# Weight low halves split between the Vector engine and GpSimd, with weight quads and first field couples prepared ahead across passes

A Trainium2 kernel in raw Bass, reviewed for correctness before it was run.

## The reference

~~~python
import numpy as np
import jax
import jax.numpy as jnp
def _softmax(x, axis=-1):
    return jax.nn.softmax(x, axis=axis)
def _gelu(x):
    return jax.nn.gelu(x, approximate=True)
def _silu(x):
    return jax.nn.silu(x)
def _sigmoid(x):
    return jax.nn.sigmoid(x)
def _layernorm(x, axis=-1, eps=1e-05):
    m = jnp.mean(x, axis=axis, keepdims=True)
    v = jnp.var(x, axis=axis, keepdims=True)
    return (x - m) / jnp.sqrt(v + eps)
def _scatter_add(tgt, idx, src, axis=0):
    return tgt.at[idx].add(src)
def _segment_sum(src, seg, n):
    return jax.ops.segment_sum(src, seg, n)
kernel_name = 'mk_dlrm_tower_d1_rec_r8_e760a1'
def setup_inputs(seed: int=0):
    np.random.seed(seed)
    _w = jnp.asarray
    def _rec_inputs():
        import jax
        import jax.numpy as jnp
        _tk = jax.random.key(seed)
        dense_ctx = jax.random.normal(jax.random.fold_in(_tk, 190), (1024, 16), jnp.float32)
        ids = jnp.stack([jax.random.randint(jax.random.fold_in(_tk, 200 + f), (1024,), 0, v, jnp.int32) for f, v in enumerate([1000, 1000, 1000, 12500, 125000, 1250, 1250, 1000, 1250, 1250, 1250, 12500, 1250, 125000, 12500, 12500, 12500, 1250, 1250, 1000, 1250, 12500, 1000, 1250, 1000, 1250, 12500, 125000, 1000, 1250, 1250, 1250])], axis=1)
        tbl_0 = 0.05 * jax.random.normal(jax.random.fold_in(_tk, 500 + 0), (1000, 64), jnp.float32)
        tbl_1 = 0.05 * jax.random.normal(jax.random.fold_in(_tk, 500 + 1), (1000, 64), jnp.float32)
        tbl_2 = 0.05 * jax.random.normal(jax.random.fold_in(_tk, 500 + 2), (1000, 64), jnp.float32)
        tbl_3 = 0.05 * jax.random.normal(jax.random.fold_in(_tk, 500 + 3), (12500, 64), jnp.float32)
        tbl_4 = 0.05 * jax.random.normal(jax.random.fold_in(_tk, 500 + 4), (125000, 64), jnp.float32)
        tbl_5 = 0.05 * jax.random.normal(jax.random.fold_in(_tk, 500 + 5), (1250, 64), jnp.float32)
        tbl_6 = 0.05 * jax.random.normal(jax.random.fold_in(_tk, 500 + 6), (1250, 64), jnp.float32)
        tbl_7 = 0.05 * jax.random.normal(jax.random.fold_in(_tk, 500 + 7), (1000, 64), jnp.float32)
        tbl_8 = 0.05 * jax.random.normal(jax.random.fold_in(_tk, 500 + 8), (1250, 64), jnp.float32)
        tbl_9 = 0.05 * jax.random.normal(jax.random.fold_in(_tk, 500 + 9), (1250, 64), jnp.float32)
        tbl_10 = 0.05 * jax.random.normal(jax.random.fold_in(_tk, 500 + 10), (1250, 64), jnp.float32)
        tbl_11 = 0.05 * jax.random.normal(jax.random.fold_in(_tk, 500 + 11), (12500, 64), jnp.float32)
        tbl_12 = 0.05 * jax.random.normal(jax.random.fold_in(_tk, 500 + 12), (1250, 64), jnp.float32)
        tbl_13 = 0.05 * jax.random.normal(jax.random.fold_in(_tk, 500 + 13), (125000, 64), jnp.float32)
        tbl_14 = 0.05 * jax.random.normal(jax.random.fold_in(_tk, 500 + 14), (12500, 64), jnp.float32)
        tbl_15 = 0.05 * jax.random.normal(jax.random.fold_in(_tk, 500 + 15), (12500, 64), jnp.float32)
        tbl_16 = 0.05 * jax.random.normal(jax.random.fold_in(_tk, 500 + 16), (12500, 64), jnp.float32)
        tbl_17 = 0.05 * jax.random.normal(jax.random.fold_in(_tk, 500 + 17), (1250, 64), jnp.float32)
        tbl_18 = 0.05 * jax.random.normal(jax.random.fold_in(_tk, 500 + 18), (1250, 64), jnp.float32)
        tbl_19 = 0.05 * jax.random.normal(jax.random.fold_in(_tk, 500 + 19), (1000, 64), jnp.float32)
        tbl_20 = 0.05 * jax.random.normal(jax.random.fold_in(_tk, 500 + 20), (1250, 64), jnp.float32)
        tbl_21 = 0.05 * jax.random.normal(jax.random.fold_in(_tk, 500 + 21), (12500, 64), jnp.float32)
        tbl_22 = 0.05 * jax.random.normal(jax.random.fold_in(_tk, 500 + 22), (1000, 64), jnp.float32)
        tbl_23 = 0.05 * jax.random.normal(jax.random.fold_in(_tk, 500 + 23), (1250, 64), jnp.float32)
        tbl_24 = 0.05 * jax.random.normal(jax.random.fold_in(_tk, 500 + 24), (1000, 64), jnp.float32)
        tbl_25 = 0.05 * jax.random.normal(jax.random.fold_in(_tk, 500 + 25), (1250, 64), jnp.float32)
        tbl_26 = 0.05 * jax.random.normal(jax.random.fold_in(_tk, 500 + 26), (12500, 64), jnp.float32)
        tbl_27 = 0.05 * jax.random.normal(jax.random.fold_in(_tk, 500 + 27), (125000, 64), jnp.float32)
        tbl_28 = 0.05 * jax.random.normal(jax.random.fold_in(_tk, 500 + 28), (1000, 64), jnp.float32)
        tbl_29 = 0.05 * jax.random.normal(jax.random.fold_in(_tk, 500 + 29), (1250, 64), jnp.float32)
        tbl_30 = 0.05 * jax.random.normal(jax.random.fold_in(_tk, 500 + 30), (1250, 64), jnp.float32)
        tbl_31 = 0.05 * jax.random.normal(jax.random.fold_in(_tk, 500 + 31), (1250, 64), jnp.float32)
        _rk = jax.random.fold_in(_tk, 7)
        W_top1 = 0.0441942 * jax.random.normal(jax.random.fold_in(_tk, 801), (512, 512), jnp.float32)
        W_top2 = 0.0441942 * jax.random.normal(jax.random.fold_in(_tk, 802), (512, 256), jnp.float32)
        W_top3 = 0.0625 * jax.random.normal(jax.random.fold_in(_tk, 803), (256, 1), jnp.float32)
        b_top1 = jnp.zeros((512,), jnp.float32)
        b_top2 = jnp.zeros((256,), jnp.float32)
        return (dense_ctx, ids, tbl_0, tbl_1, tbl_2, tbl_3, tbl_4, tbl_5, tbl_6, tbl_7, tbl_8, tbl_9, tbl_10, tbl_11, tbl_12, tbl_13, tbl_14, tbl_15, tbl_16, tbl_17, tbl_18, tbl_19, tbl_20, tbl_21, tbl_22, tbl_23, tbl_24, tbl_25, tbl_26, tbl_27, tbl_28, tbl_29, tbl_30, tbl_31, W_top1, b_top1, W_top2, b_top2, W_top3)
    dense_ctx, ids, tbl_0, tbl_1, tbl_2, tbl_3, tbl_4, tbl_5, tbl_6, tbl_7, tbl_8, tbl_9, tbl_10, tbl_11, tbl_12, tbl_13, tbl_14, tbl_15, tbl_16, tbl_17, tbl_18, tbl_19, tbl_20, tbl_21, tbl_22, tbl_23, tbl_24, tbl_25, tbl_26, tbl_27, tbl_28, tbl_29, tbl_30, tbl_31, W_top1, b_top1, W_top2, b_top2, W_top3 = _rec_inputs()
    def _L0_rec_setup():
        import jax, jax.numpy as jnp
        import numpy as np
        FIELDS = 32
        EMBED = 64
        BATCH = 1024
        PAIR = FIELDS * (FIELDS - 1) // 2
        def _pair_ids(fields):
            pairs = np.array([(i, j) for i in range(fields - 1) for j in range(i + 1, fields)], dtype=np.int32)
            return (jnp.asarray(pairs[:, 0]), jnp.asarray(pairs[:, 1]))
        key = jax.random.key(seed)
        k1, k2 = jax.random.split(key)
        inputs = jax.random.normal(k1, (BATCH, FIELDS, EMBED), dtype=jnp.float32)
        w = 0.05 * jax.random.normal(k2, (PAIR, EMBED, EMBED), dtype=jnp.float32)
        return {'inputs': inputs, 'w': w}
    _L0_rec_all = _L0_rec_setup()
    _L0_rec_in = {k: v for k, v in _L0_rec_all.items() if k in ('w',)}
    del _L0_rec_all
    return {'dense_ctx': dense_ctx, 'ids': ids, 'tbl_0': tbl_0, 'tbl_1': tbl_1, 'tbl_2': tbl_2, 'tbl_3': tbl_3, 'tbl_4': tbl_4, 'tbl_5': tbl_5, 'tbl_6': tbl_6, 'tbl_7': tbl_7, 'tbl_8': tbl_8, 'tbl_9': tbl_9, 'tbl_10': tbl_10, 'tbl_11': tbl_11, 'tbl_12': tbl_12, 'tbl_13': tbl_13, 'tbl_14': tbl_14, 'tbl_15': tbl_15, 'tbl_16': tbl_16, 'tbl_17': tbl_17, 'tbl_18': tbl_18, 'tbl_19': tbl_19, 'tbl_20': tbl_20, 'tbl_21': tbl_21, 'tbl_22': tbl_22, 'tbl_23': tbl_23, 'tbl_24': tbl_24, 'tbl_25': tbl_25, 'tbl_26': tbl_26, 'tbl_27': tbl_27, 'tbl_28': tbl_28, 'tbl_29': tbl_29, 'tbl_30': tbl_30, 'tbl_31': tbl_31, 'W_top1': W_top1, 'b_top1': b_top1, 'W_top2': W_top2, 'b_top2': b_top2, 'W_top3': W_top3, 'L0_rec_w': _L0_rec_in['w']}
def reference(dense_ctx, ids, tbl_0, tbl_1, tbl_2, tbl_3, tbl_4, tbl_5, tbl_6, tbl_7, tbl_8, tbl_9, tbl_10, tbl_11, tbl_12, tbl_13, tbl_14, tbl_15, tbl_16, tbl_17, tbl_18, tbl_19, tbl_20, tbl_21, tbl_22, tbl_23, tbl_24, tbl_25, tbl_26, tbl_27, tbl_28, tbl_29, tbl_30, tbl_31, W_top1, b_top1, W_top2, b_top2, W_top3, L0_rec_w):
    import jax
    import jax.numpy as jnp
    def _L0_rec_ref(inputs, w):
        import jax, jax.numpy as jnp
        import numpy as np
        FIELDS = 32
        EMBED = 64
        BATCH = 1024
        PAIR = FIELDS * (FIELDS - 1) // 2
        def _pair_ids(fields):
            pairs = np.array([(i, j) for i in range(fields - 1) for j in range(i + 1, fields)], dtype=np.int32)
            return (jnp.asarray(pairs[:, 0]), jnp.asarray(pairs[:, 1]))
        ids_x, ids_y = _pair_ids(FIELDS)
        p = inputs[:, ids_x, :]
        q = inputs[:, ids_y, :]
        pw = jnp.einsum('bpi,pij->bpj', p, w)
        out = jnp.einsum('bpj,bpj->bp', pw, q)
        return out
    e = jnp.stack([tbl_0[ids[:, 0]], tbl_1[ids[:, 1]], tbl_2[ids[:, 2]], tbl_3[ids[:, 3]], tbl_4[ids[:, 4]], tbl_5[ids[:, 5]], tbl_6[ids[:, 6]], tbl_7[ids[:, 7]], tbl_8[ids[:, 8]], tbl_9[ids[:, 9]], tbl_10[ids[:, 10]], tbl_11[ids[:, 11]], tbl_12[ids[:, 12]], tbl_13[ids[:, 13]], tbl_14[ids[:, 14]], tbl_15[ids[:, 15]], tbl_16[ids[:, 16]], tbl_17[ids[:, 17]], tbl_18[ids[:, 18]], tbl_19[ids[:, 19]], tbl_20[ids[:, 20]], tbl_21[ids[:, 21]], tbl_22[ids[:, 22]], tbl_23[ids[:, 23]], tbl_24[ids[:, 24]], tbl_25[ids[:, 25]], tbl_26[ids[:, 26]], tbl_27[ids[:, 27]], tbl_28[ids[:, 28]], tbl_29[ids[:, 29]], tbl_30[ids[:, 30]], tbl_31[ids[:, 31]]], axis=1)
    z = _L0_rec_ref(e, L0_rec_w)
    z = z.reshape(z.shape[0], -1)
    h = jnp.concatenate([z, dense_ctx], axis=1)
    h = jnp.maximum(h @ W_top1 + b_top1, 0.0)
    h = jnp.maximum(h @ W_top2 + b_top2, 0.0)
    y = h @ W_top3
    return y
_drawn_inputs = setup_inputs
def setup_inputs(seed=0):
    import zlib
    import numpy as np
    out = dict(_drawn_inputs(seed))
    spreads = {'b_top1': (0.0, 0.1), 'b_top2': (0.0, 0.1)}
    factors = {'tbl_0': 6.501,
     'tbl_1': 5.968,
     'tbl_2': 5.791,
     'tbl_3': 5.427,
     'tbl_4': 4.961,
     'tbl_5': 6.49,
     'tbl_6': 5.802,
     'tbl_7': 5.008,
     'tbl_8': 5.6,
     'tbl_9': 5.824,
     'tbl_10': 5.786,
     'tbl_11': 5.262,
     'tbl_12': 5.217,
     'tbl_13': 5.163,
     'tbl_14': 5.799,
     'tbl_15': 5.619,
     'tbl_16': 5.125,
     'tbl_17': 6.087,
     'tbl_18': 5.061,
     'tbl_19': 5.75,
     'tbl_20': 5.258,
     'tbl_21': 5.324,
     'tbl_22': 5.897,
     'tbl_23': 5.896,
     'tbl_24': 5.653,
     'tbl_25': 5.573,
     'tbl_26': 5.782,
     'tbl_27': 5.623,
     'tbl_28': 6.027,
     'tbl_29': 5.853,
     'tbl_30': 5.813,
     'tbl_31': 6.111}
    for name, (base, spread) in spreads.items():
        noise = np.random.default_rng([zlib.crc32(name.encode()), seed]).standard_normal(out[name].shape)
        drawn = base * np.exp(spread * noise) if base else spread * noise
        out[name] = jnp.asarray(drawn.astype(out[name].dtype))
    for name, factor in factors.items():
        out[name] = (out[name] * factor).astype(out[name].dtype)
    return out
~~~

## The kernel before

This version passed the check below.

~~~python
from contextlib import ExitStack
import concourse.bass as bass
from concourse import mybir
FIELDS, EMBED, BATCH, DENSE = 32, 64, 1024, 16
PAIRS = FIELDS * (FIELDS - 1) // 2
P = 128
COLS = 512
PASSES = BATCH // COLS
CHUNKS = COLS // P
COUPLES = FIELDS // 2
TILES = COUPLES * COUPLES
QUAD = 4
QUADS = TILES // QUAD
DUOS = TILES // 2
BLOCK = 16
BLOCKS = QUADS // BLOCK
H1, H2 = 512, 256
MLP_DUOS = 4
SLOTS = DUOS + MLP_DUOS
PS_BUFS = 3
W_RING = 4
S_RING = 4
Q_RING = 4
PROD_RING = 2
LOOKAHEAD = 2
def tile_of(t):
    j = int(t ** 0.5 + 1e-9)
    return t - j * j, j
def first_duo(j):
    return j * j // 2
def transpose_at(j):
    return max(0, first_duo(j) - LOOKAHEAD)
def nth(h, n, per_pass):
    return h * per_pass + (per_pass + n)
def build(nc, out, ids, tables, wtiles, wtop1, btop1, wtop2, btop2, wtop3, dense_rows, eye, ones):
    f32, f32r, i32 = mybir.dt.float32, mybir.dt.float32r, mybir.dt.int32
    u32 = mybir.dt.uint32
    ALU = mybir.AluOpType
    ACT = mybir.ActivationFunctionType
    ctx = ExitStack()
    with ctx:
        def sb(name, shape, dt=f32):
            return ctx.enter_context(nc.sbuf_tensor(name, shape, dt))
        def ps(name, shape):
            return ctx.enter_context(nc.psum_tensor(name, shape, f32))
        def sem(name):
            return ctx.enter_context(nc.semaphore(name))
        rows = sb("rows", [P, COUPLES, CHUNKS, 2 * EMBED])
        xs = sb("xs", [P, FIELDS, COLS], f32r)
        qs = sb("qs", [P, Q_RING, COLS])
        wraw = sb("wraw", [P, W_RING, QUAD * P])
        whigh = sb("whigh", [P, S_RING, QUAD * P], f32r)
        wlow = sb("wlow", [P, S_RING, QUAD * P], f32r)
        prod = sb("prod", [P, PROD_RING * QUAD, COLS])
        zs = sb("zs", [P, BLOCKS, COLS])
        h1s = sb("h1s", [P, H1 // P, COLS])
        h2s = sb("h2s", [P, H2 // P, COLS])
        ys = sb("ys", [1, BATCH])
        wt1 = sb("wt1", [P, BLOCKS, H1])
        wt2 = sb("wt2", [P, H1 // P, H2])
        wt3 = sb("wt3", [P, H2 // P])
        b1 = sb("b1", [P, H1 // P])
        b2 = sb("b2", [P, H2 // P])
        idx = sb("idx", [P, PASSES * COUPLES * CHUNKS * 2], i32)
        ident = sb("ident", [P, P])
        window = sb("window", [P, 62])
        pbuf = ps("pbuf", [P, 2 * PS_BUFS, COLS])
        zacc = ps("zacc", [P, COLS])
        tps = ps("tps", [P, COLS])
        ids_loaded = sem("ids_loaded")
        consts_loaded = sem("consts_loaded")
        mlp_loaded = sem("mlp_loaded")
        gathered = [sem(f"gathered{j}") for j in range(COUPLES)]
        raw_loaded = [sem(f"raw_loaded{s}") for s in range(W_RING)]
        transposed = sem("transposed")
        x_high = sem("x_high")
        x_ready = sem("x_ready")
        w_high = sem("w_high")
        w_ready = sem("w_ready")
        products = sem("products")
        drained = sem("drained")
        summed = sem("summed")
        z_ready = sem("z_ready")
        dense_loaded = sem("dense_loaded")
        y_stored = sem("y_stored")
        block = ctx.enter_context(nc.Block())
        @block.sync
        def _(sp):
            sp.dma_start(idx[:], ids).then_inc(ids_loaded, 16)
            sp.dma_start(ident[:], eye).then_inc(consts_loaded, 16)
            sp.dma_start(window[:], ones).then_inc(consts_loaded, 16)
            with sp.Fori(0, PASSES) as h:
                for q in range(QUADS):
                    slot = q % W_RING
                    sp.wait_ge(w_ready, nth(h, q - W_RING + 1, QUADS))
                    for half in range(2):
                        sp.dma_start(wraw[EMBED * half:EMBED * (half + 1), slot, :],
                                     wtiles[q]).then_inc(raw_loaded[slot], 16)
                    if q == 8:
                        sp.wait_ge(products, nth(h, DUOS + 2 - SLOTS, SLOTS))
                        sp.dma_start(zs[:], dense_rows[bass.ds(h, 1)].rearrange("o p b c -> (o p) b c")
                                     ).then_inc(dense_loaded, 16)
            sp.wait_ge(drained, SLOTS * (PASSES + 1))
            sp.dma_start(out, ys[:]).then_inc(y_stored, 16)
            sp.wait_ge(y_stored, 16)
        @block.gpsimd
        def _(pool):
            pool.wait_ge(ids_loaded, 16)
            for h in range(PASSES):
                for j in range(COUPLES):
                    pool.wait_ge(transposed, nth(h, j + 1 - COUPLES, COUPLES))
                    for c in range(CHUNKS):
                        for f in range(2):
                            n = ((h * COUPLES + j) * CHUNKS + c) * 2 + f
                            pool.indirect_dma_start(
                                rows[:, j, c, f * EMBED:(f + 1) * EMBED], None, tables[2 * j + f],
                                bass.IndirectOffsetOnAxis(ap=idx[:, n:n + 1].bitcast(u32), axis=0),
                            ).then_inc(gathered[j], 16)
        @block.scalar
        def _(act):
            act.dma_start(wt1[:], wtop1).then_inc(mlp_loaded, 16)
            act.dma_start(wt2[:], wtop2).then_inc(mlp_loaded, 16)
            act.dma_start(wt3[:], wtop3).then_inc(mlp_loaded, 16)
            act.dma_start(b1[:], btop1).then_inc(mlp_loaded, 16)
            act.dma_start(b2[:], btop2).then_inc(mlp_loaded, 16)
            act.sem_inc(w_high, QUADS)
            act.sem_inc(x_high, COUPLES)
            def high_halves_of_quad(h, q):
                slot = q % W_RING
                act.wait_ge(raw_loaded[slot], h * (32 * QUADS // W_RING) + 32 * (q // W_RING + 1))
                act.wait_ge(products, nth(h, before(2 * (q - S_RING) + 2), SLOTS))
                nc.scalar.activation(whigh[:, q % S_RING, :], wraw[:, slot, :], ACT.Copy).then_inc(w_high, 1)
            def before(n):
                return n if n > 0 else n - MLP_DUOS
            def high_halves_of_couple(h, j):
                act.wait_ge(transposed, nth(h, j + 1, COUPLES))
                if j >= Q_RING:
                    act.wait_ge(drained, nth(h, first_duo(j - Q_RING + 1) + 1, SLOTS))
                else:
                    act.wait_ge(drained, nth(h, 0, SLOTS))
                nc.scalar.activation(qs[:, j % Q_RING, :], tps[:], ACT.Copy)
                last = ((COUPLES - 1) ** 2 + min(2 * j + 1, 2 * COUPLES - 2)) // 2 + 1
                act.wait_ge(products, nth(h, last - SLOTS, SLOTS))
                for f in range(2):
                    a = EMBED * f
                    done = nc.scalar.activation(xs[a:a + EMBED, 2 * j + f, :], tps[a:a + EMBED, :], ACT.Copy)
                done.then_inc(x_high, 1)
            with act.Fori(0, PASSES) as h:
                for q in range(QUADS + S_RING):
                    for j in range(COUPLES):
                        if transpose_at(j) // 2 + S_RING == q:
                            high_halves_of_couple(h, j)
                    if q < QUADS:
                        high_halves_of_quad(h, q)
        @block.vector
        def _(dve):
            dve.sem_inc(x_ready, COUPLES)
            dve.sem_inc(w_ready, QUADS)
            dve.sem_inc(drained, SLOTS)
            dve.sem_inc(z_ready, BLOCKS)
            dve.wait_ge(mlp_loaded, 5 * 16)
            def low_halves_of_quad(h, q):
                dve.wait_ge(w_high, nth(h, q + 1, QUADS))
                nc.vector.tensor_tensor(wlow[:, q % S_RING, :], wraw[:, q % W_RING, :],
                                        whigh[:, q % S_RING, :].bitcast(f32), ALU.subtract).then_inc(w_ready, 1)
            def low_halves_of_couple(h, j):
                dve.wait_ge(x_high, nth(h, j + 1, COUPLES))
                for f in range(2):
                    a, b = EMBED * f, EMBED * (1 - f)
                    done = nc.vector.tensor_tensor(xs[b:b + EMBED, 2 * j + f, :], tps[a:a + EMBED, :],
                                                   xs[a:a + EMBED, 2 * j + f, :].bitcast(f32), ALU.subtract)
                done.then_inc(x_ready, 1)
            def multiply_duo(h, d):
                dve.wait_ge(products, nth(h, d + 1, SLOTS))
                dve.wait_ge(summed, nth(h, d // 2 + 1 - PROD_RING, QUADS))
                at, to = d % PS_BUFS * 2, d % (2 * PROD_RING) * 2
                ja, jb = tile_of(2 * d)[1] % Q_RING, tile_of(2 * d + 1)[1] % Q_RING
                if ja == jb:
                    q = qs[:, ja:ja + 1, :].to_broadcast([P, 2, COLS])
                    nc.vector.tensor_tensor(prod[:, to:to + 2, :], pbuf[:, at:at + 2, :], q,
                                            ALU.mult).then_inc(drained, 1)
                else:
                    nc.vector.tensor_tensor(prod[:, to, :], pbuf[:, at, :], qs[:, ja, :], ALU.mult)
                    nc.vector.tensor_tensor(prod[:, to + 1, :], pbuf[:, at + 1, :], qs[:, jb, :],
                                            ALU.mult).then_inc(drained, 1)
            def keep_block(h, b):
                dve.wait_ge(summed, nth(h, BLOCK * (b + 1), QUADS))
                if b == 0:
                    dve.wait_ge(dense_loaded, h * 16 + 16)
                nc.vector.tensor_tensor(zs[:, b, :], zacc[:], zs[:, b, :], ALU.add).then_inc(z_ready, 1)
            def relu_duo(h, n, to, bias):
                dve.wait_ge(products, nth(h, DUOS + n + 1, SLOTS))
                for m in range(2):
                    at = (DUOS + n) % PS_BUFS * 2 + m
                    done = nc.vector.tensor_scalar(to[:, m, :], pbuf[:, at, :], bias[:, m:m + 1], 0.0,
                                                   ALU.add, ALU.max)
                done.then_inc(drained, 1)
            with dve.Fori(0, PASSES) as h:
                for q in range(S_RING):
                    low_halves_of_quad(h, q)
                for d in range(DUOS):
                    for j in range(COUPLES):
                        if min(transpose_at(j) + 1, first_duo(j)) == d:
                            low_halves_of_couple(h, j)
                    multiply_duo(h, d)
                    q = d // 2
                    if d % 2 == 0 and q >= 1 and q + S_RING - 1 < QUADS:
                        low_halves_of_quad(h, q + S_RING - 1)
                    if d % 2 and q and q % BLOCK == 0:
                        keep_block(h, q // BLOCK - 1)
                keep_block(h, BLOCKS - 1)
                relu_duo(h, 0, h1s[:, 0:2, :], b1[:, 0:2])
                relu_duo(h, 1, h1s[:, 2:4, :], b1[:, 2:4])
                relu_duo(h, 2, h2s, b2)
                dve.wait_ge(products, nth(h, SLOTS, SLOTS))
                nc.vector.tensor_copy(ys[:, bass.ds(h * COLS, COLS)], pbuf[0:1, (SLOTS - 1) % PS_BUFS * 2, :]).then_inc(drained, 1)
        @block.tensor
        def _(pe):
            pe.sem_inc(transposed, COUPLES)
            pe.sem_inc(products, SLOTS)
            pe.sem_inc(summed, QUADS)
            pe.wait_ge(consts_loaded, 2 * 16)
            pe.wait_ge(mlp_loaded, 5 * 16)
            def transpose_couple(h, j):
                pe.wait_ge(gathered[j], (h + 1) * (16 * 2 * CHUNKS))
                pe.wait_ge(x_ready, nth(h, j, COUPLES))
                for c in range(CHUNKS):
                    done = nc.tensor.transpose(tps[:, c * P:(c + 1) * P], rows[:, j, c, :], ident[:])
                done.then_inc(transposed, 1)
            def products_of_duo(h, d):
                if d % 2 == 0:
                    pe.wait_ge(w_ready, nth(h, d // 2 + 1, QUADS))
                pe.wait_ge(drained, nth(h, d + 1 - PS_BUFS, SLOTS))
                for t in range(2 * d, 2 * d + 2):
                    i, j = tile_of(t)
                    if i == 2 * j:
                        pe.wait_ge(x_ready, nth(h, j + 1, COUPLES))
                    at = slice(t % QUAD * P, (t % QUAD + 1) * P)
                    to = pbuf[:, d % PS_BUFS * 2 + t % 2, :]
                    nc.tensor.matmul(to, whigh[:, t // QUAD % S_RING, at], xs[:, i, :], start=True, stop=False)
                    done = nc.tensor.matmul(to, wlow[:, t // QUAD % S_RING, at], xs[:, i, :],
                                            start=False, stop=True)
                done.then_inc(products, 1)
            def sum_quad(h, q):
                pe.wait_ge(drained, nth(h, 2 * q + 2, SLOTS))
                k = q % BLOCK
                if k == 0:
                    pe.wait_ge(z_ready, nth(h, q // BLOCK, BLOCKS))
                for g in range(QUAD):
                    done = nc.tensor.matmul(zacc[32 * g:32 * (g + 1), :], window[:, 30 - 2 * k:62 - 2 * k],
                                            prod[:, q % PROD_RING * QUAD + g, :],
                                            start=(k == 0), stop=(k == BLOCK - 1))
                done.then_inc(summed, 1)
            def layer(n, m, weights, inputs, kbs, first, last):
                for kb in kbs:
                    done = nc.tensor.matmul(pbuf[:, (DUOS + n) % PS_BUFS * 2 + m % 2, :],
                                            weights[:, kb, m * P:(m + 1) * P], inputs[:, kb, :],
                                            start=(kb == first), stop=(kb == last))
                return done
            with pe.Fori(0, PASSES) as h:
                for d in range(DUOS):
                    for j in range(COUPLES):
                        if transpose_at(j) == d:
                            transpose_couple(h, j)
                    products_of_duo(h, d)
                    if d % 2 and d > 1:
                        sum_quad(h, d // 2 - 1)
                last = BLOCKS - 1
                pe.wait_ge(drained, nth(h, DUOS + 1 - PS_BUFS, SLOTS))
                pe.wait_ge(z_ready, nth(h, last, BLOCKS))
                for m in range(2):
                    layer(0, m, wt1, zs, range(last), 0, last)
                sum_quad(h, QUADS - 1)
                pe.wait_ge(drained, nth(h, DUOS + 2 - PS_BUFS, SLOTS))
                for m in range(2, 4):
                    layer(1, m, wt1, zs, range(last), 0, last)
                pe.wait_ge(z_ready, nth(h, BLOCKS, BLOCKS))
                for n in range(2):
                    for m in range(2 * n, 2 * n + 2):
                        done = layer(n, m, wt1, zs, [last], 0, last)
                    done.then_inc(products, 1)
                pe.wait_ge(drained, nth(h, DUOS + 1, SLOTS))
                for m in range(2):
                    layer(2, m, wt2, h1s, [0, 1], 0, 3)
                pe.wait_ge(drained, nth(h, DUOS + 2, SLOTS))
                for m in range(2):
                    done = layer(2, m, wt2, h1s, [2, 3], 0, 3)
                done.then_inc(products, 1)
                pe.wait_ge(drained, nth(h, DUOS + 3, SLOTS))
                for kb in range(2):
                    done = nc.tensor.matmul(pbuf[0:1, (SLOTS - 1) % PS_BUFS * 2, :], wt3[:, kb:kb + 1],
                                            h2s[:, kb, :], start=(kb == 0), stop=(kb == 1))
                done.then_inc(products, 1)
def kernel(**inputs):
    import numpy as np
    import concourse.bacc as bacc
    from concourse import mybir as mb
    from concourse.bass_utils import run_bass_kernel_spmd
    w = np.asarray(inputs["L0_rec_w"])
    ids = np.asarray(inputs["ids"])
    dense = np.asarray(inputs["dense_ctx"])
    wtop1 = np.asarray(inputs["W_top1"])
    pair, n = {}, 0
    for i in range(FIELDS - 1):
        for j in range(i + 1, FIELDS):
            pair[i, j] = n
            n += 1
    wtiles = np.zeros((QUADS, EMBED, QUAD, 2, EMBED), np.float32)
    wt1 = np.zeros((P, BLOCKS, H1), np.float32)
    dense_rows = np.zeros((PASSES, P, BLOCKS, COLS), np.float32)
    for t in range(TILES):
        i, j = tile_of(t)
        q, g = t // QUAD, t % QUAD
        for s in range(2):
            row, b = 32 * g + 2 * (q % BLOCK) + s, q // BLOCK
            if 2 * j + s > i:
                wtiles[q, :, g, s] = w[pair[i, 2 * j + s]]
                wt1[row, b] = wtop1[pair[i, 2 * j + s]]
            else:
                wt1[row, b] = wtop1[PAIRS + j]
                for h in range(PASSES):
                    dense_rows[h, row, b] = dense[h * COLS:(h + 1) * COLS, j]
    window = np.zeros((P, 62), np.float32)
    window[:EMBED, 30] = 1
    window[EMBED:, 31] = 1
    arrays = {
        "ids_d": ids.reshape(PASSES, CHUNKS, P, COUPLES, 2).transpose(2, 0, 3, 1, 4).reshape(P, -1),
        "wtiles_d": wtiles.reshape(QUADS, EMBED, QUAD * P),
        "wtop1_d": wt1,
        "btop1_d": np.asarray(inputs["b_top1"]).reshape(H1 // P, P).T,
        "wtop2_d": np.asarray(inputs["W_top2"]).reshape(H1 // P, P, H2).transpose(1, 0, 2),
        "btop2_d": np.asarray(inputs["b_top2"]).reshape(H2 // P, P).T,
        "wtop3_d": np.asarray(inputs["W_top3"]).reshape(H2 // P, P).T,
        "dense_d": dense_rows,
        "eye_d": np.eye(P, dtype=np.float32),
        "window_d": window,
    }
    for f in range(FIELDS):
        arrays[f"tbl_{f}_d"] = np.asarray(inputs[f"tbl_{f}"])
    arrays = {k: np.ascontiguousarray(v) for k, v in arrays.items()}
    nc = bacc.Bacc("TRN2", target_bir_lowering=False, num_devices=1)
    ap = {k: nc.dram_tensor(k, v.shape, mb.dt.from_np(v.dtype), kind="ExternalInput").ap()
          for k, v in arrays.items()}
    out = nc.dram_tensor("y_d", (1, BATCH), mb.dt.float32, kind="ExternalOutput").ap()
    build(nc, out, ap["ids_d"], [ap[f"tbl_{f}_d"] for f in range(FIELDS)], ap["wtiles_d"], ap["wtop1_d"],
          ap["btop1_d"], ap["wtop2_d"], ap["btop2_d"], ap["wtop3_d"], ap["dense_d"], ap["eye_d"],
          ap["window_d"])
    r = run_bass_kernel_spmd(nc, [arrays], core_ids=[0])
    return r.results[0]["y_d"].reshape(BATCH, 1)
~~~

## The change

The change takes work off the Vector engine by moving 18 of the 64 weight low-half subtractions to GpSimd, interleaved there with the embedding gathers. It also removes the bubble at each pass start. The first four weight quads and first two field couples are prepared before the loop, and each trip prepares those of the next pass under its own last duos. The wait for the MLP weights moves down to where they are first needed.

~~~diff
--- before.py
+++ after.py
@@ -22,15 +22,24 @@
 S_RING = 4
 Q_RING = 4
 PROD_RING = 2
 LOOKAHEAD = 2
+AHEAD = 2
+POOL_QUADS = [q for q in range(28, QUADS) if q % 2]
+GATHERS_BETWEEN = 4
+DVE_QUADS = QUADS - len(POOL_QUADS)
+POOL_FROM = 0.8125
+POOL_NEXT = 112
 def tile_of(t):
     j = int(t ** 0.5 + 1e-9)
     return t - j * j, j
 def first_duo(j):
     return j * j // 2
-def transpose_at(j):
-    return max(0, first_duo(j) - LOOKAHEAD)
+def couples_at(d):
+    at = {j: max(0, first_duo(j) - LOOKAHEAD) for j in range(AHEAD, COUPLES)}
+    for n in range(AHEAD):
+        at[COUPLES + n] = DUOS - 4 * (AHEAD - n)
+    return [j for j in at if at[j] == d]
 def nth(h, n, per_pass):
     return h * per_pass + (per_pass + n)
 def build(nc, out, ids, tables, wtiles, wtop1, btop1, wtop2, btop2, wtop3, dense_rows, eye, ones):
     f32, f32r, i32 = mybir.dt.float32, mybir.dt.float32r, mybir.dt.int32
@@ -76,27 +85,39 @@
         x_high = sem("x_high")
         x_ready = sem("x_ready")
         w_high = sem("w_high")
         w_ready = sem("w_ready")
+        w_ready_pool = sem("w_ready_pool")
         products = sem("products")
         drained = sem("drained")
         summed = sem("summed")
         z_ready = sem("z_ready")
         dense_loaded = sem("dense_loaded")
         y_stored = sem("y_stored")
+        def wait_low(eng, h, q):
+            past, of = divmod(q, QUADS)
+            if of in POOL_QUADS:
+                eng.wait_ge(w_ready_pool, nth(h, past * len(POOL_QUADS) + POOL_QUADS.index(of) + 1,
+                                              len(POOL_QUADS)))
+            else:
+                n = sum(x not in POOL_QUADS for x in range(of + 1))
+                eng.wait_ge(w_ready, nth(h, past * DVE_QUADS + n, DVE_QUADS))
         block = ctx.enter_context(nc.Block())
         @block.sync
         def _(sp):
             sp.dma_start(idx[:], ids).then_inc(ids_loaded, 16)
+            def load_quad(q):
+                for half in range(2):
+                    sp.dma_start(wraw[EMBED * half:EMBED * (half + 1), q % W_RING, :],
+                                 wtiles[q % QUADS]).then_inc(raw_loaded[q % W_RING], 16)
+            for q in range(W_RING):
+                load_quad(q)
             sp.dma_start(ident[:], eye).then_inc(consts_loaded, 16)
             sp.dma_start(window[:], ones).then_inc(consts_loaded, 16)
             with sp.Fori(0, PASSES) as h:
-                for q in range(QUADS):
-                    slot = q % W_RING
-                    sp.wait_ge(w_ready, nth(h, q - W_RING + 1, QUADS))
-                    for half in range(2):
-                        sp.dma_start(wraw[EMBED * half:EMBED * (half + 1), slot, :],
-                                     wtiles[q]).then_inc(raw_loaded[slot], 16)
+                for q in range(W_RING, QUADS + W_RING):
+                    wait_low(sp, h, q - W_RING)
+                    load_quad(q)
                     if q == 8:
                         sp.wait_ge(products, nth(h, DUOS + 2 - SLOTS, SLOTS))
                         sp.dma_start(zs[:], dense_rows[bass.ds(h, 1)].rearrange("o p b c -> (o p) b c")
                                      ).then_inc(dense_loaded, 16)
@@ -104,19 +125,42 @@
             sp.dma_start(out, ys[:]).then_inc(y_stored, 16)
             sp.wait_ge(y_stored, 16)
         @block.gpsimd
         def _(pool):
+            pool.sem_inc(w_ready_pool, len(POOL_QUADS))
             pool.wait_ge(ids_loaded, 16)
+            def gather(h, j, c, f):
+                if h and not c and not f:
+                    pool.wait_ge(transposed, nth(h, j + 1 - COUPLES, COUPLES))
+                n = ((h * COUPLES + j) * CHUNKS + c) * 2 + f
+                pool.indirect_dma_start(
+                    rows[:, j, c, f * EMBED:(f + 1) * EMBED], None, tables[2 * j + f],
+                    bass.IndirectOffsetOnAxis(ap=idx[:, n:n + 1].bitcast(u32), axis=0),
+                ).then_inc(gathered[j], 16)
+            def low_halves_of_quad(h, q):
+                pool.wait_ge(w_high, nth(h, q + 1, QUADS))
+                nc.gpsimd.tensor_tensor(wlow[:, q % S_RING, :], wraw[:, q % W_RING, :],
+                                        whigh[:, q % S_RING, :].bitcast(f32), ALU.subtract
+                                        ).then_inc(w_ready_pool, 1)
+            left = [(h, j, c, f) for h in range(PASSES) for j in range(COUPLES)
+                    for c in range(CHUNKS) for f in range(2)]
+            first = int(len(left) // PASSES * POOL_FROM)
+            for g in left[:first]:
+                gather(*g)
+            left = left[first:]
             for h in range(PASSES):
-                for j in range(COUPLES):
-                    pool.wait_ge(transposed, nth(h, j + 1 - COUPLES, COUPLES))
-                    for c in range(CHUNKS):
-                        for f in range(2):
-                            n = ((h * COUPLES + j) * CHUNKS + c) * 2 + f
-                            pool.indirect_dma_start(
-                                rows[:, j, c, f * EMBED:(f + 1) * EMBED], None, tables[2 * j + f],
-                                bass.IndirectOffsetOnAxis(ap=idx[:, n:n + 1].bitcast(u32), axis=0),
-                            ).then_inc(gathered[j], 16)
+                for q in POOL_QUADS:
+                    low_halves_of_quad(h, q)
+                    for g in left[:GATHERS_BETWEEN]:
+                        gather(*g)
+                    left = left[GATHERS_BETWEEN:]
+                if h == 0:
+                    n = max(0, int(POOL_NEXT) - (2 * COUPLES * CHUNKS * 2 - len(left) - COUPLES * CHUNKS * 2))
+                    for g in left[:n]:
+                        gather(*g)
+                    left = left[n:]
+            for g in left:
+                gather(*g)
         @block.scalar
         def _(act):
             act.dma_start(wt1[:], wtop1).then_inc(mlp_loaded, 16)
             act.dma_start(wt2[:], wtop2).then_inc(mlp_loaded, 16)
@@ -124,52 +168,57 @@
             act.dma_start(b1[:], btop1).then_inc(mlp_loaded, 16)
             act.dma_start(b2[:], btop2).then_inc(mlp_loaded, 16)
             act.sem_inc(w_high, QUADS)
             act.sem_inc(x_high, COUPLES)
+            def duos_before(n):
+                return n if n > 0 else n - MLP_DUOS
             def high_halves_of_quad(h, q):
                 slot = q % W_RING
                 act.wait_ge(raw_loaded[slot], h * (32 * QUADS // W_RING) + 32 * (q // W_RING + 1))
-                act.wait_ge(products, nth(h, before(2 * (q - S_RING) + 2), SLOTS))
+                act.wait_ge(products, nth(h, duos_before(2 * (q - S_RING) + 2), SLOTS))
                 nc.scalar.activation(whigh[:, q % S_RING, :], wraw[:, slot, :], ACT.Copy).then_inc(w_high, 1)
-            def before(n):
-                return n if n > 0 else n - MLP_DUOS
             def high_halves_of_couple(h, j):
+                past, of = divmod(j, COUPLES)
                 act.wait_ge(transposed, nth(h, j + 1, COUPLES))
                 if j >= Q_RING:
                     act.wait_ge(drained, nth(h, first_duo(j - Q_RING + 1) + 1, SLOTS))
                 else:
                     act.wait_ge(drained, nth(h, 0, SLOTS))
                 nc.scalar.activation(qs[:, j % Q_RING, :], tps[:], ACT.Copy)
-                last = ((COUPLES - 1) ** 2 + min(2 * j + 1, 2 * COUPLES - 2)) // 2 + 1
-                act.wait_ge(products, nth(h, last - SLOTS, SLOTS))
+                last = ((COUPLES - 1) ** 2 + min(2 * of + 1, 2 * COUPLES - 2)) // 2 + 1
+                act.wait_ge(products, nth(h, last + (past - 1) * SLOTS, SLOTS))
                 for f in range(2):
                     a = EMBED * f
-                    done = nc.scalar.activation(xs[a:a + EMBED, 2 * j + f, :], tps[a:a + EMBED, :], ACT.Copy)
+                    done = nc.scalar.activation(xs[a:a + EMBED, 2 * of + f, :], tps[a:a + EMBED, :], ACT.Copy)
                 done.then_inc(x_high, 1)
+            for q in range(S_RING - 1):
+                high_halves_of_quad(0, q)
+            for j in range(AHEAD):
+                high_halves_of_couple(0, j)
+            high_halves_of_quad(0, S_RING - 1)
             with act.Fori(0, PASSES) as h:
-                for q in range(QUADS + S_RING):
-                    for j in range(COUPLES):
-                        if transpose_at(j) // 2 + S_RING == q:
+                for q in range(S_RING, QUADS + S_RING):
+                    for d in (2 * (q - S_RING), 2 * (q - S_RING) + 1):
+                        for j in couples_at(d):
                             high_halves_of_couple(h, j)
-                    if q < QUADS:
-                        high_halves_of_quad(h, q)
+                    high_halves_of_quad(h, q)
         @block.vector
         def _(dve):
             dve.sem_inc(x_ready, COUPLES)
-            dve.sem_inc(w_ready, QUADS)
+            dve.sem_inc(w_ready, DVE_QUADS)
             dve.sem_inc(drained, SLOTS)
             dve.sem_inc(z_ready, BLOCKS)
-            dve.wait_ge(mlp_loaded, 5 * 16)
             def low_halves_of_quad(h, q):
                 dve.wait_ge(w_high, nth(h, q + 1, QUADS))
                 nc.vector.tensor_tensor(wlow[:, q % S_RING, :], wraw[:, q % W_RING, :],
                                         whigh[:, q % S_RING, :].bitcast(f32), ALU.subtract).then_inc(w_ready, 1)
             def low_halves_of_couple(h, j):
                 dve.wait_ge(x_high, nth(h, j + 1, COUPLES))
                 for f in range(2):
                     a, b = EMBED * f, EMBED * (1 - f)
-                    done = nc.vector.tensor_tensor(xs[b:b + EMBED, 2 * j + f, :], tps[a:a + EMBED, :],
-                                                   xs[a:a + EMBED, 2 * j + f, :].bitcast(f32), ALU.subtract)
+                    i = (2 * j + f) % FIELDS
+                    done = nc.vector.tensor_tensor(xs[b:b + EMBED, i, :], tps[a:a + EMBED, :],
+                                                   xs[a:a + EMBED, i, :].bitcast(f32), ALU.subtract)
                 done.then_inc(x_ready, 1)
             def multiply_duo(h, d):
                 dve.wait_ge(products, nth(h, d + 1, SLOTS))
                 dve.wait_ge(summed, nth(h, d // 2 + 1 - PROD_RING, QUADS))
@@ -194,21 +243,25 @@
                     at = (DUOS + n) % PS_BUFS * 2 + m
                     done = nc.vector.tensor_scalar(to[:, m, :], pbuf[:, at, :], bias[:, m:m + 1], 0.0,
                                                    ALU.add, ALU.max)
                 done.then_inc(drained, 1)
+            low_halves_of_quad(0, 0)
+            for j in range(AHEAD):
+                low_halves_of_couple(0, j)
+            for q in range(1, S_RING):
+                low_halves_of_quad(0, q)
             with dve.Fori(0, PASSES) as h:
-                for q in range(S_RING):
-                    low_halves_of_quad(h, q)
                 for d in range(DUOS):
-                    for j in range(COUPLES):
-                        if min(transpose_at(j) + 1, first_duo(j)) == d:
-                            low_halves_of_couple(h, j)
+                    q = d // 2
+                    for j in couples_at(d - 1) + (couples_at(0) if d == 0 else []) if d != 1 else []:
+                        low_halves_of_couple(h, j)
                     multiply_duo(h, d)
-                    q = d // 2
-                    if d % 2 == 0 and q >= 1 and q + S_RING - 1 < QUADS:
+                    if d % 2 == 0 and q > 0 and (q + S_RING - 1) % QUADS not in POOL_QUADS:
                         low_halves_of_quad(h, q + S_RING - 1)
                     if d % 2 and q and q % BLOCK == 0:
                         keep_block(h, q // BLOCK - 1)
+                low_halves_of_quad(h, QUADS + S_RING - 1)
+                dve.wait_ge(mlp_loaded, 5 * 16)
                 keep_block(h, BLOCKS - 1)
                 relu_duo(h, 0, h1s[:, 0:2, :], b1[:, 0:2])
                 relu_duo(h, 1, h1s[:, 2:4, :], b1[:, 2:4])
                 relu_duo(h, 2, h2s, b2)
@@ -219,18 +272,22 @@
             pe.sem_inc(transposed, COUPLES)
             pe.sem_inc(products, SLOTS)
             pe.sem_inc(summed, QUADS)
             pe.wait_ge(consts_loaded, 2 * 16)
-            pe.wait_ge(mlp_loaded, 5 * 16)
             def transpose_couple(h, j):
-                pe.wait_ge(gathered[j], (h + 1) * (16 * 2 * CHUNKS))
+                gathers = 16 * 2 * CHUNKS
+                if j < COUPLES:
+                    pe.wait_ge(gathered[j], (h + 1) * gathers)
+                else:
+                    assert PASSES == 2
+                    pe.wait_ge(gathered[j % COUPLES], PASSES * gathers)
                 pe.wait_ge(x_ready, nth(h, j, COUPLES))
                 for c in range(CHUNKS):
-                    done = nc.tensor.transpose(tps[:, c * P:(c + 1) * P], rows[:, j, c, :], ident[:])
+                    done = nc.tensor.transpose(tps[:, c * P:(c + 1) * P], rows[:, j % COUPLES, c, :], ident[:])
                 done.then_inc(transposed, 1)
             def products_of_duo(h, d):
                 if d % 2 == 0:
-                    pe.wait_ge(w_ready, nth(h, d // 2 + 1, QUADS))
+                    wait_low(pe, h, d // 2)
                 pe.wait_ge(drained, nth(h, d + 1 - PS_BUFS, SLOTS))
                 for t in range(2 * d, 2 * d + 2):
                     i, j = tile_of(t)
                     if i == 2 * j:
@@ -256,19 +313,21 @@
                     done = nc.tensor.matmul(pbuf[:, (DUOS + n) % PS_BUFS * 2 + m % 2, :],
                                             weights[:, kb, m * P:(m + 1) * P], inputs[:, kb, :],
                                             start=(kb == first), stop=(kb == last))
                 return done
+            for j in range(AHEAD):
+                transpose_couple(0, j)
             with pe.Fori(0, PASSES) as h:
                 for d in range(DUOS):
-                    for j in range(COUPLES):
-                        if transpose_at(j) == d:
-                            transpose_couple(h, j)
+                    for j in couples_at(d):
+                        transpose_couple(h, j)
                     products_of_duo(h, d)
                     if d % 2 and d > 1:
                         sum_quad(h, d // 2 - 1)
                 last = BLOCKS - 1
                 pe.wait_ge(drained, nth(h, DUOS + 1 - PS_BUFS, SLOTS))
                 pe.wait_ge(z_ready, nth(h, last, BLOCKS))
+                pe.wait_ge(mlp_loaded, 5 * 16)
                 for m in range(2):
                     layer(0, m, wt1, zs, range(last), 0, last)
                 sum_quad(h, QUADS - 1)
                 pe.wait_ge(drained, nth(h, DUOS + 2 - PS_BUFS, SLOTS))
~~~

## The check

The check is the build for the chip, then a run in the instruction-level simulator with its race detector on. The run must end, and the outputs must be finite and agree with the reference within bounds. The ways it can end:

A. it passes
B. a data race: two accesses to the same memory (SBUF, PSUM or DRAM) that nothing orders, a PSUM bank conflict among them
C. a semaphore race: a wait that different increments can meet, or an increment or clear that is not ordered with a wait and can change what the wait sees
D. deadlock or hang: instructions wait on each other for ever, whether the build finds the cycle, the simulator stops, or the run times out
E. NaN or inf turns up in an output or on the way
F. wrong values: finite, but they differ from the reference by more than the check allows
G. a read of memory that was never written or still holds another tile's data, or an access out of bounds
H. the build refuses the kernel: no space, an operand or instruction that the hardware rules do not allow, or a check of the builder such as low-precision accumulation
I. the chip stops the program with an error

## The review, before the run

The places most at risk are the new wrap-around indices and the second low-half producer.

**Low-half counts.** `POOL_QUADS` is 29, 31, …, 63, which is 18 quads, so `DVE_QUADS` is 46. The Vector engine does quads 0..3 in the prologue. Each trip then does `q + S_RING - 1` = 4..66 without the pool quads, and 67 after the duos: 42 + 4 = 46. `w_ready` therefore starts at 46, is 50 after the prologue, and meets `nth(h, n, 46)` in both passes. GpSimd adds 18 per pass to `w_ready_pool`, starting from 18. Each semaphore has one producing engine working in order, so no wait can be met by the wrong increment.

**wraw, whigh, wlow.** The load of quad q waits on `wait_low(sp, h, q - W_RING)`, the last reader of that slot. ACT needs `raw_loaded` of 512h + 32(q//4+1). The prologue gives 32 per slot and each trip gives 16 × 32, so quad 64 needs 544, which is exact. Before rewriting `whigh`, ACT waits for products `2*(q-S_RING)+2`. `w_high` carries that order to whichever engine writes `wlow`, so slots passing between Vector and GpSimd are ordered through PE and ACT. The surplus loads of pass 1 (64..67) are all awaited and consumed.

**Couples 16 and 17.** The prologue does two couples and each trip does 2..17, so `transposed`, `x_high` and `x_ready` still advance 16 per pass.
- `xs`: fields 0,1 are last read in tile 226 (duo 113), and ACT waits for 114 products. Fields 2,3 end in tile 228 (duo 114), and the wait is 115.
- `qs`: slot 0 held couple 12, used up to duo 84, and the wait is 85 drained. Slot 1 held couple 13, used up to duo 97, and the wait is 99.
- `tps`: each transpose waits on `x_ready` of the previous couple, which follows both ACT's and Vector's reads.
- In pass 1 these couples transpose valid `rows` again, and nothing uses the result.

**Vector placement.** The conditional expression parses as `(... + ...) if d != 1 else []`. Couple 2 comes at d = 0 and every other couple at its transpose duo plus one. Couple 15 comes at 111, before its first duo 112. Nothing is skipped or repeated.

**Gathers.** 104 are issued first (couples 0..12). Then 72 follow the pool quads: couples 13..15, then couples 0..5 of pass 1. Then 112 − 48 = 64 more (couples 6..13), and the last 16 in pass 1. Every pass-1 couple waits on `transposed` at its first gather, and GpSimd's order covers the other seven. That transpose waited for 128, so the two passes do not mix in `gathered[j]`.

**Deadlock.**
- Couple 13 needs quads 29 and 31 done on GpSimd and is transposed at duo 82.
- Couple 15 follows quad 39 and is due at duo 110.
- Couple 16 follows quad 43 and is due at duo 120.
- A couple at duo d sits on ACT behind quad d/2+3, which needs only d products. Vector, waiting at d+1, has already drained them.
- At the tail, low quad 67 needs 128 products and pool quad 63. Neither depends on the MLP.
- Couple 2 of pass 1 waits for all 264 drained, which includes the `ys` copy. The tail asks nothing of ACT in pass 1.

**MLP loads.** PE waits on `mlp_loaded` before `layer(0, ...)`. Vector waits before the last `keep_block`, ahead of any use of `b1`. `zs` is refilled only after `products` reaches 130 of the previous pass, as before.

**Unchanged.** The `prod` ring, `pbuf` slots, `zacc` groups and SBUF/PSUM sizes are untouched. The arithmetic is the same subtraction.

**Least trusted place.** `nc.gpsimd.tensor_tensor(wlow[...])` writes float32r from GpSimd, which this kernel has not done before. The operands are all SBUF, full 128 partitions, start at partition 0, and have the same dtypes as the Vector form. The Trainium skill's GPSIMD reference bars PSUM operands, and there are none. Its cross-core hazard does not arise, since no GpSimd instruction reads what another one wrote.

Chances: A 87%, B 3%, C 1%, D 3%, E 0.5%, F 1.5%, G 0.5%, H 3%, I 0.5%.

Forecast: A

## The result

The version passed the check.

## An earlier try

An earlier version of this change deadlocked:

~~~text
DeadlockException: Deadlock detected!
simulate(): machine quiescent with 6 timeline(s) still parked — deadlock:
  core 0 I-1082: parked on SemWait { wait: SyncWait { sync_type: semaphore, id: 126, ant_name: Some("w_high"), wait_mode: sem_ge_imm, wait_value: Some(158), wait_reg: None }, receive_overhead_ns: 35 }
  core 0 I-1085: parked on DeviceAcquire { device: Engine { engine: Pool, component: WAIT_STAGE }, role: OTHER, parts: DeviceParts { mask: 65535, mode: 0 } }
  core 0 I-1541: parked on SemWait { wait: SyncWait { sync_type: semaphore, id: 123, ant_name: Some("transposed"), wait_mode: sem_ge_reg, wait_value: None, wait_reg: Some("Activation_tmp_1537") }, receive_overhead_ns: 4 }
  core 0 I-218: parked on SemWait { wait: SyncWait { sync_type: semaphore, id: 127, ant_name: Some("w_ready"), wait_mode: sem_ge_reg, wait_value: None, wait_reg: Some("SP_tmp_215") }, receive_overhead_ns: 0 }
  core 0 I-2279: parked on SemWait { wait: SyncWait { sync_type: semaphore, id: 129, ant_name: Some("products"), wait_mode: sem_ge_reg, wait_value: None, wait_reg: Some("DVE_tmp_2276") }, receive_overhead_ns: 11 }
[cut]
~~~

From that version to this one:

~~~diff
--- before.py
+++ after.py
@@ -27,8 +27,8 @@
 POOL_QUADS = [q for q in range(28, QUADS) if q % 2]
 GATHERS_BETWEEN = 4
 DVE_QUADS = QUADS - len(POOL_QUADS)
-POOL_FROM = 0.75
-POOL_NEXT = 80
+POOL_FROM = 0.8125
+POOL_NEXT = 112
 def tile_of(t):
     j = int(t ** 0.5 + 1e-9)
     return t - j * j, j
~~~

## Why

**The earlier try decides the riskiest place: where the gathers sit between the low-half quads on GpSimd.** GpSimd's queue is in order. A gather placed after `low_halves_of_quad(h, q)` cannot start until ACT has made the high half of quad q.

ACT is in order too. At step q of its loop it first serves the couples of duos `2 * (q - S_RING)` and the next one, then runs `high_halves_of_quad(h, q)`. A couple transposed at duo d is therefore served at step d // 2 + 4, ahead of that step's quad. So where a couple's gathers are queued behind pool quads of the trip that serves the couple, the last of those quads must be smaller than that step.

With `POOL_FROM = 0.75` and `POOL_NEXT = 80` the count is:
- 96 gathers come first (couples 0 to 11 of pass 0).
- 72 follow the 18 pool quads (couples 12 to 15, then 0 to 4 of pass 1).
- 80 − 40 = 40 more cover couples 5 to 9 of pass 1.
- In pass 1, couple 10 is gathered after quads 29 and 31.

Couple 10 is transposed at duo 50 − 2 = 48, so ACT serves it at step 28, ahead of quads 28 and 29. In code order, GpSimd has quad 29 and then couple 10's gathers. PE has couple 10's transpose before duo 48. ACT has couple 10 and then quad 29.

GpSimd thus waits for ACT's quad 29, ACT for PE's transpose, and PE for gathers queued behind GpSimd's wait. The printed `w_high` wait of 158 is 64 + 64 + 30, which is quad 29 of pass 1. ACT is parked on `transposed`, as the cycle requires. The PE line is not among those printed; its place follows from the code.

In the passing version 112 gathers of pass 1 are done before its pool quads, so only couples 14 and 15 are left.

| Couple | Last gather follows quad | ACT step |
|---|---|---|
| 13, pass 0 | 31 | 45 |
| 14, pass 0 | 35 | 52 |
| 15, pass 0 | 39 | 59 |
| 16 | 43 | 64 |
| 17 | 47 | 66 |
| 14, pass 1 | 31 | 52 |
| 15, pass 1 | 35 | 59 |

Every gather quad is smaller than its step.

**Which constant mattered.** Both changed at once. By count, `POOL_NEXT` is the cure: with 80 and `POOL_FROM = 0.8125`, couple 10 would still follow quads 29 and 31. The parked wait lies in pass 1, so pass 0 had got past its pool quads with 0.75. By this one rule any `POOL_NEXT` below 88 leaves part of couple 10 behind quad 29, while 88 would clear it. Not run.

**Low-half counts.** `wait_low` splits the quads over two semaphores, each raised by one engine in order. The Vector engine does 4 in the prologue, then 45 + 1 = 46 per trip. Without `low_halves_of_quad(h, QUADS + S_RING - 1)`, slot 3 of `wlow` would still hold quad 63 for the next pass's quad 3, and later `w_ready` counts would be off by one. Not run.

**Ring reuse across engines.** ACT waits on `products` before rewriting a `whigh` slot. `w_high` hands that order to whichever engine writes `wlow`. SP reloads `wraw` only after `wait_low(sp, h, q - W_RING)`.

**Wrapped couples.** `of` and `i = (2 * j + f) % FIELDS` keep the `xs` indices below 32. Each trip handles couples 2 to 17, so the three couple semaphores still advance by 16 per pass.

**Not settled.** No run separates the two constants or shows the speed gained. A pass does not show which waits are redundant.

## On a chip

The simulator pass does not show that GpSimd on silicon rounds the new float32r subtraction as the Vector engine does; nothing shown covers that. The Trainium skill's GPSIMD Engine Reference says GpSimd shares SBUF interfaces with Vector instructions that have two SBUF inputs. The low-half subtractions can therefore block each other there, which bears on speed rather than on order.

## The review in hindsight

The forecast was right. The step that decided it was the "Deadlock" list, which set gather positions on GpSimd against transpose duos and found ACT's position for a couple: "A couple at duo d sits on ACT behind quad d/2+3". That is the relation the earlier try violated.

The list has one real gap. It works out couples 13, 15 and 16, all gathered in pass 0, and the gathers left for pass 1 get no more than "the last 16 in pass 1", under "Gathers". The earlier try got through pass 0 and stuck in pass 1 at quad 29. Two more sums close the gap: couple 14 follows quad 31 against ACT step 52, and couple 15 follows quad 35 against step 59. Applied to `POOL_NEXT = 80`, the same sum gives quads 29 and 31 against step 28, a cycle visible from the code alone.

The place named as least trusted, the float32r write from GpSimd, gave no trouble in the check. The gather counts set by `POOL_FROM` and `POOL_NEXT` deserved that label more.

## What to carry to other kernels

When one in-order engine gets both compute and the loads that feed other engines, a constant that sets their interleaving can be a correctness constant. For every item in every pass, write down the wait its load is queued behind, and check that nothing that meets this wait sits behind the item's own consumer. Do the sum for the later passes too, since prefetch leaves them a different remainder: the earlier try got through its first pass and stuck in its second.
